# A change to a kernel

A Trainium2 kernel in raw Bass. Each change is traced through the code before it is run; then its result is given, and at the end why.

## The inputs

The reference program's inputs, by name, type and shape:

~~~text
L0_attn_x: float32 [8, 256, 128]
L0_attn_wave_w: float32 [16, 128]
L0_attn_wave_b: float32 [16]
L0_attn_kernel_w: float32 [512, 128]
L0_attn_kernel_b: float32 [512]
L0_attn_out_w: float32 [128, 128]
L0_ffn_ln_g: float32 [128]
L0_ffn_ln_b: float32 [128]
L0_ffn_abel_w: float32 [128, 128]
L0_ffn_abel_b: float32 [128]
L0_ffn_gate_w_moe: float32 [128, 8]
L0_ffn_gate_b_moe: float32 [8]
L0_ffn_w1: float32 [8, 128, 512]
L0_ffn_b1: float32 [8, 512]
L0_ffn_w2: float32 [8, 512, 128]
L0_ffn_b2: float32 [8, 128]
L0_ffn_gens: float32 [3, 128, 128]
L0_ffn_mix_w: float32 [256, 1]
L0_ffn_mix_b: float32 [1]
L1_attn_qkv_w: float32 [384, 128]
L1_attn_qkv_b: float32 [384]
L1_attn_proj_w: float32 [128, 128]
L1_attn_proj_b: float32 [128]
L1_ffn_Wg: float32 [128, 8]
L1_ffn_W1: float32 [8, 128, 256]
L1_ffn_W2: float32 [8, 128, 256]
L1_ffn_W3: float32 [8, 256, 128]
~~~

## The kernel

This version passes the check below. Parts that the changes do not touch are left out, as marked.

~~~python
from contextlib import ExitStack
import concourse.bass as bass
from concourse import mybir
F32 = mybir.dt.float32
F32R = mybir.dt.float32r
U32 = mybir.dt.uint32
ALU = mybir.AluOpType
ACT = mybir.ActivationFunctionType
AX = mybir.AxisListType.X
P = 128
B, L, C = 8, 256, 128
TOK = B * L
NT = TOK // P
H0, D0, BINS, TAPS = 8, 16, 64, 32
R8 = 8
A32 = L // R8
GB = 4
NBLK = L // R8 + 1
VW = NBLK * R8
AW = VW + R8
# ... lines 21 to 46 left out
def bc(ap, axis, n):
    d = [list(x) for x in ap.ap]
    d.insert(axis, [0, n])
    return bass.AP(ap.tensor, ap.offset, d)
def build(nc, x_tok, x_T, x_conv, kw, kbias, outwT, head_rows, cst, edges, ident_d, ln_gb, abel_w, abel_b, gate_w, gate_b,
# ... lines 52 to 54 left out
        def sb(name, shape, dt=F32):
            return ctx.enter_context(nc.sbuf_tensor(name, shape, dt))
# ... lines 57 to 69 left out
    with top:
        sb, _, _ = alloc(top)
# ... lines 72 to 74 left out
        sT = sb("sT", [P, TOK])
# ... lines 76 to 82 left out
        edges_s = psb("edges_s", [P, R8, NE_])
# ... lines 84 to 89 left out
        with ExitStack() as ctx:
# ... lines 91 to 106 left out
            def _(sp):
                start_at_one(sp)
                for dst, src in ((kw_s, kw), (kb_s, kbias), (ident, ident_d), (cst_s, cst), (edges_s, edges)):
                    sp.dma_start(dst[:], src).then_inc(loaded, 16)
                with sp.Fori(0, NT // 2) as r:
                    for u in range(2):
                        sp.wait_ge(mm[u], 1 + r)
                        sp.dma_start(xs[u][:], x_conv[bass.ds(r * 2 + u, 1), :, :].rearrange("o c p -> (o c) p"))\
# ... lines 115 to 130 left out
            def _(act):
                with act.Fori(0, NT // 2) as r:
                    for u in range(2):
                        act.wait_ge(k_out[u], 1 + r + 1)
                        act.dma_start(kd[bass.ds(r * 2 + u, 1), :, :].rearrange("o p n -> (o p) n"), kst[u][:])\
# ... lines 136 to 146 left out
            def _(v):
                v.wait_ge(loaded, 1 + 80)
                with v.Fori(0, NT // 2) as r:
                    for u in range(2):
                        v.wait_ge(mm[u], 1 + r + 1)
                        nc.vector.tensor_tensor(wave[:, bass.ds(r * 2 + u, 1), :], bc(wps[u][:, 0:16], 1, 1),
# ... lines 153 to 157 left out
                nc.vector.memset(sT[:, 0:1], 0.0).then_inc(wave_done, 1)
# ... lines 159 to 170 left out
        with ExitStack() as ctx:
# ... lines 172 to 190 left out
            def _(pool):
                nc.gpsimd.memset(ea[:, :, 1].rearrange("p n h s -> p n (h s)"), 2.0)
                for r in range(R8):
                    part = cnt[:, pair(r), :]
                    nc.gpsimd.tensor_tensor(part, bc(edges_s[:, r, :], 1, 2 * H0), bc(param(O0, r), 2, NE_),
                                            ALU.subtract).then_inc(raw_half, 1)
                    pool.wait_ge(raw_half, r + 1)
                    nc.gpsimd.tensor_tensor(part, part, bc(param(INV, r), 2, NE_), ALU.mult).then_inc(raw_ready, 1)
                for r in range(R8):
                    pool.wait_ge(nl_ready, r + 1)
                    for side in range(2):
                        for g in range(2):
                            rows = slice((2 * r + g) * H0, (2 * r + g + 1) * H0)
                            last = nc.gpsimd.tensor_tensor(dls[:, 2 * r + g, side], nls[:, side, rows, 1:],
                                                           nls[:, side, rows, 0:W1], ALU.subtract)
# ... lines 206 to 208 left out
            def _(v):
# ... lines 210 to 233 left out
                assert SQUARINGS == R8
# ... lines 235 to 240 left out
                                                            gp2[:, half, 0:384], ALU.mult, ALU.add))
                    counts(step)
                n += 1
                v.wait_ge(pe_done, n)
                link(nc.vector.tensor_tensor(r01[:], gp[:, 0, 0:P], Y[:, 0, :], ALU.add))
                link(nc.vector.tensor_tensor(r01[:], r01[:], Y[:, 1, :], ALU.add))
                n += 1
                v.wait_ge(pe_done, n)
                link(nc.vector.tensor_copy(r01T[:], gp[:, 1, 0:P]))
                n += 1
                v.wait_ge(pe_done, n)
                link(nc.vector.tensor_tensor(rot[:], gp2[:, 0, 0:P], r01[:], ALU.add))
                link(nc.vector.tensor_tensor(rot[:], rot[:], Y[:, 2, :], ALU.add))
                link(nc.vector.tensor_tensor(rot[:], rot[:], ident[:], ALU.add))
                whole = lambda k: par[:, k].rearrange("p n h -> p (n h)")
                for side, add, cmp, lim in ((0, 0.0, ALU.is_ge, float(TAPS)), (1, -1.0, ALU.is_le, 0.0)):
                    count = cnt[:, :, BINS + 1 + side:BINS + 2 + side].rearrange("p n e -> p (n e)")
                    edge = bc(edges_s[:, :, BINS + 1 + side:BINS + 2 + side].rearrange("p r e -> p (r e)"), 2, 2 * H0)
                    s0, s1 = sm[:, 0], sm[:, 1]
                    counted(nc.vector.scalar_tensor_tensor(s0, count, add - MAGIC, whole(FR), ALU.add, ALU.mult))
                    counted(nc.vector.tensor_tensor(s1.rearrange("p (r m) -> p r m", r=R8),
                                                    s0.rearrange("p (r m) -> p r m", r=R8), edge, ALU.subtract))
                    counted(nc.vector.tensor_tensor(s1, s1, whole(O0), ALU.add))
                    counted(nc.vector.scalar_tensor_tensor(s1, s1, -1.0, s1, ALU.mult, ALU.max))
                    counted(nc.vector.tensor_scalar(s0, count, lim + MAGIC, 4.0, cmp, ALU.mult))
                    counted(nc.vector.tensor_tensor(
                        ea[:, :, 0, :, side], s1.rearrange("p (n h) -> p n h", n=NT),
                        s0.rearrange("p (n h) -> p n h", n=NT), ALU.add))
            @block.tensor
            def _(pe):
                d = 2
                for k in range(DEGREE, 1, -1):
                    pe.wait_ge(dve, d)
                    for m in range(3):
                        last = nc.tensor.matmul(gp[:, 0, m * P:(m + 1) * P], gs[:, 3 + m, :], Rk[:, m, :],
                                                start=True, stop=True)
                    last.then_inc(pe_done, 1)
                    d += 1
                pe.wait_ge(dve, d)
                for m in range(3):
                    last = nc.tensor.transpose(gp[:, 1, m * P:(m + 1) * P], Rk[:, m, :], ident[:])
                last.then_inc(pe_done, 1)
                d += 2
                for _ in range(SQUARINGS):
                    pe.wait_ge(dve, d)
                    for m in range(3):
                        nc.tensor.matmul(gp2[:, 0, m * P:(m + 1) * P], Y[:, 3 + m, :], Y[:, m, :],
                                         start=True, stop=True)
                    for m in range(3):
                        last = nc.tensor.matmul(gp2[:, 1, m * P:(m + 1) * P], Y[:, m, :], Y[:, 3 + m, :],
                                                start=True, stop=True)
                    last.then_inc(pe_done, 1)
                    d += 2
                pe.wait_ge(dve, d)
                nc.tensor.matmul(gp[:, 0, 0:P], Y[:, 3, :], Y[:, 1, :], start=True, stop=True).then_inc(pe_done, 1)
                d += 2
                pe.wait_ge(dve, d)
                nc.tensor.transpose(gp[:, 1, 0:P], r01[:], ident[:]).then_inc(pe_done, 1)
                d += 1
                pe.wait_ge(dve, d)
                nc.tensor.matmul(gp2[:, 0, 0:P], r01T[:], Y[:, 2, :], start=True, stop=True).then_inc(pe_done, 1)
        gens_ctx.close()
        with ExitStack() as ctx:
            sb, ps, sem = alloc(ctx)
            xn = sb("xn", [P, NT, P])
            XT = sb("XT", [P, TOK])
            ow = sb("ow", [P, P])
            own_rows = sb("own_rows", [P, H0])
            owh = sb("owh", [P, H0, P])
            Ks = [sb(f"Ks{u}", [P, H0, NBLK]) for u in range(2)]
            Kr = [sb(f"Kr{u}", [P, H0, BINS]) for u in range(2)]
            tts = [sb(f"tt{u}", [P, 2, H0, VW]) for u in range(2)]
            cls = [sb(f"cl{u}", [P, 2, H0, VW]) for u in range(2)]
            Ams = [sb(f"Am{u}", [P, H0, AW]) for u in range(2)]
            AT = sb("AT", [P, 2 * H0, P])
            yS = sb("yS", [P, GB, H0, A32])
            dl = sb("dl", [P, 2, H0, W1])
            ends2 = [sb(f"ends{u}", [P, 2, H0]) for u in range(2)]
            eg = sb("eg", [P, H0, 2])
            sm = sb("sm3", [P, 1])
# ... lines 321 to 327 stand in the diff
            yps = ps("yps", [P, GB // 2, 512])
            ops = ps("ops", [P, 512])
            ld, kin = sem("ld"), [sem(f"kin{u}") for u in range(2)]
            owh_set, const_set = sem("owh_set"), sem("const_set")
            t_ready, c_ready, g_ready, a_ready = sem("t_ready"), sem("c_ready"), sem("g_ready"), sem("a_ready")
            tp_ready, at_ready, y_ready, ys_ready = sem("tp_ready"), sem("at_ready"), sem("y_ready"), sem("ys_ready")
            o_ready, o_used, A_ready = sem("o_ready"), sem("o_used"), sem("A_ready")
            dve = sem("g_dve")
            block = ctx.enter_context(nc.Block())
            flat = lambda ap: ap.rearrange("p a h v -> p (a h v)")
            def in_turn(eng, tile):
                tile(0, 0, 0, None)
                with eng.Fori(0, R8 - 1) as k:
                    tile(2 * k + 1, k, 1, (2 * k, k, 0))
                    tile(2 * k + 2, k + 1, 0, (2 * k + 1, k, 1))
                tile(NT - 1, R8 - 1, 1, (NT - 2, R8 - 1, 0))
            @block.sync
            def _(sp):
                start_at_one(sp)
                sp.dma_start(xn[:], x_tok.rearrange("(n p) c -> p n c", p=P)).then_inc(ld, 16)
                sp.dma_start(XT[:], x_T).then_inc(ld, 16)
                sp.dma_start(ow[:], outwT).then_inc(ld, 16)
                sp.dma_start(own_rows[:], head_rows).then_inc(ld, 16)
                def tile(n, r, g, before):
                    if before:
                        sp.wait_ge(A_ready, n)
                    row = H0 * BINS
                    base = kd[0:1, 0:1, 0:1]
                    off = n * (P * row)
                    for b in range(GB):
                        sp.dma_start(
                            Ks[g][b * A32:(b + 1) * A32, :, :],
                            bass.AP(base.tensor, off + b * A32 * row + A32 - 1,
                                    [[row - 1, A32], [BINS, H0], [1, NBLK]])).then_inc(kin[g], 16)
                    sp.dma_start(Kr[g][:].rearrange("p h k -> p (h k)"),
                                 bass.AP(base.tensor, off, [[row, P], [1, row]])).then_inc(kin[g], 16)
                in_turn(sp, tile)
                sp.wait_ge(ld, 1 + 64)
            @block.gpsimd
            def _(pool):
                nc.gpsimd.memset(spare[:], 0.0)
                def numbers(n, g):
                    nc.gpsimd.tensor_copy(map_s[:, g], par[:, INV2:CO + 1, bass.ds(n, 1), :].rearrange(
                        "p k a h -> p k (a h)")).then_inc(map_set, 1)
                    pool.wait_ge(map_set, 1 + n + 1)
                    nc.gpsimd.tensor_tensor(spare[:, g:g + 1], spare[:, g:g + 1], spare[:, g:g + 1], ALU.add)
                    for h in range(H0):
                        for odd in range(2):
                            last = nc.gpsimd.tensor_scalar(tts[g][:, odd, h, :], cst_s[:, 0:VW],
                                                           map_s[:, g, 0, h:h + 1], map_s[:, g, 1 + odd, h:h + 1],
                                                           ALU.mult, ALU.add)
                    last.then_inc(t_ready, 1)
                def takes_wait(g):
                    nc.gpsimd.tensor_tensor(spare[:, g:g + 1], spare[:, g:g + 1], spare[:, g:g + 1], ALU.add)
                def tile(n, r, g, before):
                    if not (isinstance(n, int) and n == NT - 1):
                        pool.wait_ge(A_ready, 1 + n)
                        numbers(n + 1, 1 - g)
                    Am = Ams[g]
                    pool.wait_ge(w_ready, 1 + n + 1)
                    if before:
                        pool.wait_ge(tp_ready, n)
                    takes_wait(g)
                    nc.gpsimd.tensor_tensor(
                        Am[:, :, bass.ds(r, VW)].rearrange("p h (c q) -> p h c q", q=R8),
                        tts[g][:, 0].rearrange("p h (c q) -> p h c q", q=R8),
                        bc(Ks[g][:], 3, R8), ALU.mult).then_inc(A_parts, 1)
                    pool.wait_ge(A_parts, 1 + 2 * n + 1)
                    takes_wait(g)
# ... lines 397 to 403 stand in the diff
                    nc.gpsimd.tensor_tensor(ab, ab, ends2[g][:].rearrange("p s h -> p h s"), ALU.subtract)\
                        .then_inc(A_ready, 1)
                numbers(0, 0)
                for u in range(2):
                    nc.gpsimd.memset(Ams[u][:].rearrange("p h v -> p (h v)"), 0.0)
                nc.gpsimd.memset(eg[:, :, 0:1], 1.0)
                nc.gpsimd.memset(eg[:, :, 1:2], -1.0).then_inc(const_set, 1)
                pool.wait_ge(const_set, 1 + 1)
                in_turn(pool, tile)
            @block.scalar
            def _(act):
                def transposed(n, r, g):
                    act.wait_ge(tp_ready, 1 + n + 1)
                    act.wait_ge(y_ready, 1 + n)
                    for k in range(4):
                        last = nc.scalar.copy(AT[:, 4 * k:4 * k + 4, :].rearrange("p a b -> p (a b)"), tp[k][:])
                    last.then_inc(at_ready, 1)
                def mixed(n, r, g):
                    act.wait_ge(y_ready, 1 + n + 1)
                    act.wait_ge(o_ready, 1 + n)
                    for k in range(GB // 2):
                        last = nc.scalar.copy(yS[:, 2 * k:2 * k + 2].rearrange("p b h a -> p (b h a)"), yps[:, k, :])
                    last.then_inc(ys_ready, 1)
# ... lines 427 to 435 stand in the diff
                            act.wait_ge(g_ready, 1 + 2 * n + 2)
                        last = nc.scalar.activation(
# ... lines 438 to 452 stand in the diff
                pe.wait_ge(ld, 1 + 64)
                with pe.Fori(0, R8) as r:
                    for g in range(2):
                        n = r * 2 + g
                        pe.wait_ge(A_ready, 1 + n + 1)
                        pe.wait_ge(at_ready, 1 + n)
                        for k in range(4):
                            for j in range(4):
                                h, jc = (4 * k + j) // 2, j % 2
                                last = nc.tensor.transpose(tp[k][:, j * P:(j + 1) * P],
                                                           Ams[g][:, h, R8 + jc * P:R8 + (jc + 1) * P], ident[:])
                        last.then_inc(tp_ready, 1)
                        pe.wait_ge(at_ready, 1 + n + 1)
                        pe.wait_ge(ys_ready, 1 + n)
                        for b in range(GB):
                            for jc in range(2):
                                last = nc.tensor.matmul(
                                    yps[:, b // 2, (b % 2) * L:(b % 2 + 1) * L], xn[:, (g * GB + b) * 2 + jc, :],
                                    AT[:].rearrange("p (h j) t -> p j h t", j=2)[:, jc, :, b * A32:(b + 1) * A32],
                                    start=(jc == 0), stop=(jc == 1))
                        last.then_inc(y_ready, 1)
                        pe.wait_ge(ys_ready, 1 + n + 1)
                        pe.wait_ge(o_used, 1 + n)
                        for h in range(H0):
                            last = nc.tensor.matmul(ops[:, 0:P], owh[:, h, :], yS[:, :, h, :],
                                                    start=(h == 0), stop=(h == H0 - 1))
                        last.then_inc(o_ready, 1)
            @block.vector
            def _(v):
                v.wait_ge(ld, 1 + 64)
                PER = 12
# ... lines 484 to 499 stand in the diff
                    for half in range(2):
                        heads = slice(half * H0 // 2, (half + 1) * H0 // 2)
                        c, t = (x[:, :, heads, :].rearrange("p a h v -> p a (h v)") for x in (cl, tt_))
                        link(nc.vector.tensor_scalar(c, c, float(TAPS // 2 - 1), MAGIC, ALU.min, ALU.add))
                        nc.vector.scalar_tensor_tensor(c, c, MAGIC, t, ALU.subtract, ALU.subtract)\
                            .then_inc(g_ready, 1)
                    v.wait_ge(kin[g], 1 + (r + 1) * 80)
                    kr = Kr[g][:, :, 0:W1]
                    kr = bass.AP(kr.tensor, kr.offset, [list(kr.ap[0]), [A32 - 1, 2], [BINS, H0], [1, W1]])
                    link(nc.vector.tensor_tensor(dl[:], dls[:, bass.ds(n, 1)].rearrange("p a s h e -> p (a s) h e"),
                                                 kr, ALU.mult))
                    link(nc.vector.tensor_reduce(ends[:].rearrange("p s h -> p (s h)"),
                                                 dl[:].rearrange("p s h e -> p (s h) e"), AX, ALU.add))
                    link(nc.vector.tensor_tensor(dW[:, :, 1:], Ks[g][:, :, 0:NBLK - 1], Ks[g][:, :, 1:],
                                                 ALU.subtract))
                    v.wait_ge(a_ready, 1 + n + 1)
                    if before is None:
                        v.wait_ge(const_set, 1 + 1)
                    ta = tt_[:, :, :, bass.ds(R8 - r, 1)]
                    tg = cl[:, 0, :, bass.ds(R8 - r, 1)]
                    d4 = [list(x) for x in ta.ap]
                    d3 = [list(x) for x in tg.ap]
                    nc.vector.memset(sm[:], 0.0)
                    link(nc.vector.tensor_copy(bass.AP(ta.tensor, ta.offset, d4[:-1] + [[L - 1, 2]]),
                                               ea[:, bass.ds(n, 1)].rearrange("p a k h s -> p (a k) h s")))
                    nc.vector.memset(sm[:], 0.0)
                    link(nc.vector.tensor_copy(bass.AP(tg.tensor, tg.offset, d3[:-1] + [[L - 1, 2]]), eg[:]))
                    blk = lambda t: t[:].rearrange("p a h (c q) -> p (a h c) q", q=R8)[:, :, 0:1]\
                        .rearrange("p c q -> p (c q)")
                    q1f, q2f = (t[:].rearrange("p a h c -> p (a h c)") for t in (q1, q2))
# ... lines 530 to 546 stand in the diff
        xT_all = sb("xT_all", [P, TOK])
        return finish(nc, top, alloc, start_at_one, ident, ones_row, eps_t, sT, rot, xs_all, xT_all, ln_gb, abel_w, abel_b, gate_w, gate_b,
                      w1, b1, w2, b2, mix_w, mix_b, wqkv, bqkv, wv, bv, proj_w, proj_b, wg, w31, w32, w33, out)
def finish(nc, top, alloc, start_at_one, ident, ones_row, eps_t, sT, rot, xs_all, xT_all, ln_gb, abel_w, abel_b, gate_w, gate_b,
           w1, b1, w2, b2, mix_w, mix_b, wqkv, bqkv, wv, bv, proj_w, proj_b, wg, w31, w32, w33, out):
    def norm_link(link, v, src, dst, mv, stats, std, sqrt_go, sqrt_done, n, count, done=None, parts=1):
        for t in range(count):
            ins = nc.vector.bn_stats(stats[:, t, :], src[:, t, :])
        link(ins)
        one = lambda k: stats[:, 0:count, k:k + 1]
        link(nc.vector.tensor_tensor(mv[:, 0:count, 0:1], one(1), one(4), ALU.add))
        link(nc.vector.tensor_tensor(one(0), one(1), one(4), ALU.subtract))
        link(nc.vector.tensor_tensor(one(2), one(2), one(5), ALU.add))
        link(nc.vector.scalar_tensor_tensor(one(0), one(0), C / 4.0, one(0), ALU.mult, ALU.mult))
        link(nc.vector.tensor_scalar(mv[:, 0:count, 0:1], mv[:, 0:count, 0:1], 0.5, None, ALU.mult))
        nc.vector.tensor_tensor(mv[:, 0:count, 1:2], one(2), one(0), ALU.add).then_inc(sqrt_go, 1)
        v.wait_ge(sqrt_done, 1 + n + 1)
        link(nc.vector.reciprocal(std[:, 0:count], std[:, 0:count]))
        for t in range(count):
            ins = nc.vector.tensor_scalar(dst[:, t, :], src[:, t, :], mv[:, t, 0:1], std[:, t:t + 1],
                                          ALU.subtract, ALU.mult)
            if done is not None and (t + 1) % (count // parts) == 0:
                ins.then_inc(done, 1)
        if done is None:
            link(ins)
    def route_link(link, v, lg_ps, lg, m8, i8, i8f, dd, wd, it8, exp_go, exp_done, bias=None):
        if bias is None:
            link(nc.vector.tensor_copy(lg[:], lg_ps))
        else:
            link(nc.vector.tensor_tensor(lg[:], lg_ps, bc(bias, 1, NT), ALU.add))
        for t in range(NT):
            ins = nc.vector.max(m8[:, t, :], lg[:, t, :])
        link(ins)
        for t in range(NT):
            ins = nc.vector.max_index(i8[:, t, :], m8[:, t, :], lg[:, t, :])
        link(ins)
        link(nc.vector.tensor_copy(i8f[:], i8[:, :, 0:2]))
        nc.vector.tensor_tensor(dd[:, :, 0:1], m8[:, :, 1:2], m8[:, :, 0:1], ALU.subtract).then_inc(exp_go, 1)
        v.wait_ge(exp_done, 1 + 1)
        link(nc.vector.tensor_scalar(dd[:, :, 1:2], dd[:, :, 0:1], 1.0, None, ALU.add))
        link(nc.vector.reciprocal(dd[:, :, 1:2], dd[:, :, 1:2]))
        link(nc.vector.tensor_tensor(dd[:, :, 0:1], dd[:, :, 0:1], dd[:, :, 1:2], ALU.mult))
        for t in range(NT):
            nc.vector.tensor_scalar(wd[:, t, :], it8[:], i8f[:, t, 0:1], dd[:, t, 1:2], ALU.is_equal, ALU.mult)
            last = nc.vector.tensor_scalar(lg[:, t, :], it8[:], i8f[:, t, 1:2], dd[:, t, 0:1],
                                           ALU.is_equal, ALU.mult)
        link(last)
        link(nc.vector.tensor_tensor(wd[:], wd[:], lg[:], ALU.add))
    flat2 = lambda ap: ap.rearrange("p a b -> p (a b)")
    sb, _, _ = alloc(top)
    wqk = sb("wqk", [P, 2, 4, P])
    bqk = sb("bqk", [P, 2, 4])
    lo_bias = sb("lo_bias", [P, 2, 4])
    lo_row = sb("lo_row", [P, 2])
    wvs = sb("wvs", [P, C])
    bvr = sb("bvr", [1, C])
    pw = sb("pw", [P, C])
    pbr = sb("pbr", [1, C])
    with ExitStack() as ctx:
        sb, ps, sem = alloc(ctx)
        w1s = sb("w1s", [P, E, DF])
        w2s = sb("w2s", [P, E, 4, C])
        b1s = sb("b1s", [P, E * 4])
        b2s = sb("b2s", [E, C])
        aw = sb("aw", [P, C])
        abr = sb("abr", [1, C])
        gw = sb("gw", [P, E])
        gbr = sb("gbr", [P, E])
        gb = sb("gb", [P, 2])
        mixs = sb("mixs", [P, 2, C])
        mb = sb("mb", [P, 1])
        it8 = sb("it8", [P, E])
        x1 = sb("x1", [P, NT, C])
        xh = sb("xh", [P, NT, C])
        xnT = sb("xnT", [P, TOK])
        w1h, w1l = sb("w1h", [P, E, DF], F32R), sb("w1l", [P, E, DF], F32R)
        xnh, xnl = sb("xnh", [P, TOK], F32R), sb("xnl", [P, TOK], F32R)
        stats = sb("stats", [P, NT, 6])
        mv = sb("mv", [P, NT, 2])
        std = sb("std", [P, NT])
# ... lines 627 to 657 left out
        def _(sp):
            start_at_one(sp)
            for dst, src in ((w1s[:], w1.rearrange("e d f -> d e f")),
# ... lines 661 to 664 left out
                sp.dma_start(dst, src).then_inc(wl, 16)
            for dst, src in ((wqk[:].rearrange("p a b c -> p (a b c)"), wqkv),
# ... lines 667 to 669 left out
                sp.dma_start(dst, src).then_inc(weights_in, 16)
# ... lines 671 to 673 left out
        def _(pool):
# ... lines 675 to 678 left out
            nc.gpsimd.tensor_tensor(flat2(w1l[:]), flat2(w1s[:]), flat2(w1h[:]).bitcast(F32), ALU.subtract)\
                .then_inc(w_low, 1)
            for b in range(NT // TC):
                part = slice(b * CH, (b + 1) * CH)
                pool.wait_ge(x_high, 1 + b + 1)
                nc.gpsimd.tensor_tensor(xnl[:, part], xnT[:, part], xnh[:, part].bitcast(F32), ALU.subtract)\
# ... lines 685 to 688 left out
        def _(pe):
            pe.wait_ge(begun, 1)
            for t in range(NT):
                last = nc.tensor.transpose(bank(t), sT[:, t * P:(t + 1) * P], ident[:])
# ... lines 693 to 711 left out
            with pe.Fori(0, TOK // CH) as q:
                def up(e):
                    for k in range(4):
# ... lines 715 to 719 left out
                        for w, x in ((w1h, xnh), (w1h, xnl), (w1l, xnh)):
                            last = nc.tensor.matmul(hps[m % 2], w[:, e, k * P:(k + 1) * P], x[:, bass.ds(q * CH, CH)],
# ... lines 722 to 760 left out
        def _(act):
# ... lines 762 to 768 left out
            nc.scalar.copy(flat2(w1h[:]), flat2(w1s[:])).then_inc(w_high, 1)
            for b in range(NT // TC):
                act.wait_ge(xn_ready, 1 + b + 1)
                nc.scalar.copy(xnh[:, b * CH:(b + 1) * CH], xnT[:, b * CH:(b + 1) * CH]).then_inc(x_high, 1)
# ... lines 773 to 787 left out
            for b in range(NT // TC):
                nc.scalar.copy(wT[:, b * CH:(b + 1) * CH], wide[0:E, b, :]).then_inc(wT_ready, 1)
            for b in range(NT // TC):
                act.wait_ge(tp_m, 1 + b + 1)
                nc.scalar.copy(moeT[:, b * CH:(b + 1) * CH], wide[:, b, :]).then_inc(moeT_ready, 1)
# ... lines 793 to 795 left out
            for b in range(NT // TC):
                act.wait_ge(tp_y, 1 + b + 1)
                nc.scalar.copy(xT_all[:, b * CH:(b + 1) * CH], wide[:, b, :]).then_inc(x2T_done, 1)
            act.wait_ge(x2T_done, 1 + NT // TC)
        @block.vector
        def _(v):
# ... lines 802 to 817 left out
            with v.Fori(0, TOK // CH) as q:
                linked = loop_link(dve_loop, v, q, E * (TC - 1))
                for e in range(E):
                    v.wait_ge(e_ready, 1 + q * E + e + 1)
                    for t in range(TC):
                        tile = bass.ds(q * TC + t, 1)
# ... lines 824 to 847 left out
            link(nc.vector.tensor_tensor(flat2(nona[:]), flat2(nona[:]), flat2(abel[:]), ALU.subtract))
# ... lines 849 to 857 left out
    sb, _, _ = alloc(top)
# ... lines 859 to 863 left out
    with ExitStack() as ctx:
        sb, ps, sem = alloc(ctx)
        xb = sb("xb", [P, L])
        hi = [sb(f"hi{u}", [P, 2, L], F32R) for u in range(2)]
        qf = [sb(f"qf{u}", [P, 4, L], F32R) for u in range(2)]
        kf = [sb(f"kf{u}", [P, 4, L], F32R) for u in range(2)]
# ... lines 870 to 872 left out
        pt = [sb(f"pt{u}", [P, 2, L]) for u in range(4)]
# ... lines 874 to 876 left out
        oT = sb("oT", [P, L])
# ... lines 878 to 887 left out
        o_ready, ot_ready, oT_done, pj_ready, pj_used = (sem(k) for k in ("o_ready5", "ot_ready", "oT_done",
# ... lines 889 to 903 left out
        def _(sp):
            start_at_one(sp)
            for dst, src in ((wgs[:], wg), (wa[:], w31.rearrange("e d f -> d e f")),
                             (wb[:], w32.rearrange("e d f -> d e f")),
                             (wc[:], w33.rearrange("e (k f) d -> f e k d", f=P))):
                sp.dma_start(dst, src).then_inc(ffn1_in, 16)
            sp.wait_ge(ffn1_in, 1 + 64)
        @block.gpsimd
        def _(pool):
# ... lines 913 to 918 left out
            with pool.Fori(0, B) as b:
                pool.wait_ge(proj_ready, 1 + PJ * b)
                nc.gpsimd.tensor_copy(xb[:], xT_all[:, bass.ds(b * L, L)]).then_inc(staged, 1)
# ... lines 922 to 926 left out
            for low, high, whole in ((wal, wah, wa), (wbl, wbh, wb)):
                nc.gpsimd.tensor_tensor(flat2(low[:]), flat2(whole[:]), flat2(high[:]).bitcast(F32), ALU.subtract)
        @block.tensor
        def _(pe):
            pe.wait_ge(begun5, 1)
            def project(b, i, which, pair, waits=True):
                pe.wait_ge(proj_used, PJ * b + i) if waits else None
                for j in range(2):
                    g = 2 * pair + j
                    last = nc.tensor.matmul(qk_ps[i % 2][:, j * L:(j + 1) * L], wqk[:, which, g, :], xb[:],
                                            start=True, stop=(i < 4))
                    if i >= 4:
                        for t in range(2):
                            last = nc.tensor.matmul(qk_ps[i % 2][:, j * L + t * P:j * L + (t + 1) * P],
# ... lines 941 to 943 left out
            def scores(b, u, h, out_ps, stat, mov, ready):
                rows = slice(32 * (h % 4), 32 * (h % 4) + 32)
                for t in range(2):
                    last = nc.tensor.matmul(out_ps[h % 2][:, t * L:(t + 1) * L],
# ... lines 948 to 950 left out
            def values(b, u, h):
# ... lines 952 to 956 left out
                for tk in range(2):
                    last = nc.tensor.matmul(o_ps[g // 2][slot, (g % 2) * L:(g % 2 + 1) * L], va[u][:, tk, h, :],
# ... lines 959 to 961 left out
            def batch(b, u, before):
                if b is not None:
                    pe.wait_ge(staged, 1 + b + 1)
                    if before is not None:
                        pe.wait_ge(o_ready, 1 + before)
# ... lines 967 to 998 left out
                if before is not None:
# ... lines 1000 to 1002 left out
                    for t in range(2):
                        for g in range(4):
                            last = nc.tensor.transpose(qk_ps[t][:, g * P:(g + 1) * P],
                                                       os_[:, g // 2, (g % 2) * L + t * P:(g % 2) * L + (t + 1) * P],
                                                       ident[:])
                    last.then_inc(ob_ready, 1)
                    pe.wait_ge(o_ready, 1 + before + 1)
# ... lines 1010 to 1013 left out
                    for t in range(2):
                        nc.tensor.matmul(tail_ps[:, L + t * C:L + (t + 1) * C], oT[:, t * P:(t + 1) * P], pw[:],
                                         start=True, stop=False)
                        last = nc.tensor.matmul(tail_ps[:, L + t * C:L + (t + 1) * C], ones_row[:], pbr[:],
# ... lines 1018 to 1021 left out
        def _(act):
            act.wait_ge(begun5, 1)
            def high(b, i, which, pair):
                act.wait_ge(proj_ready, 1 + PJ * b + i + 1)
                for j in range(2):
                    g = 2 * pair + j
                    last = nc.scalar.activation(hi[i % 2][:, j, :], qk_ps[i % 2][:, j * L:(j + 1) * L], ACT.Identity,
                                                bias=lo_bias[:, which, g:g + 1], scale=lo_row[:, which:which + 1])
                last.then_inc(hi_ready, 1)
            def batch(b, u, before):
# ... lines 1032 to 1034 left out
                if before is not None:
# ... lines 1036 to 1042 left out
                    for j in range(2):
                        last = nc.scalar.copy(os_[:, j, :], o_ps[j][:])
# ... lines 1045 to 1050 left out
        def _(v):
            v.wait_ge(begun5, 1)
            v.wait_ge(pool_set, 1 + 4)
            def split(b, i, u, which, pair):
                v.wait_ge(hi_ready, 1 + PJ * b + i + 1)
                dst = (qf, kf)[which][u]
                for j in range(2):
                    g = 2 * pair + j
                    last = nc.vector.scalar_tensor_tensor(dst[:, g, :], qk_ps[i % 2][:, j * L:(j + 1) * L],
                                                          bqk[:, which, g:g + 1], hi[i % 2][:, j, :].bitcast(F32),
                                                          ALU.add, ALU.subtract)
                last.then_inc(proj_used, 1)
            def batch(b, u, before):
# ... lines 1064 to 1084 left out
                if before is not None:
# ... lines 1086 to 1095 left out
                    last.then_inc(o_ready, 1)
                    v.wait_ge(ot_ready, 1 + before + 1)
                    nc.vector.tensor_copy(oT[:], tail_ps[:, 0:L]).then_inc(oT_done, 1)
                    v.wait_ge(pj_ready, 1 + before + 1)
                    x2 = xs_all[:, bass.ds(before * 2, 2), :]
                    nc.vector.tensor_tensor(x2, tail_ps[:, L:L + 2 * C].rearrange("p (t c) -> p t c", t=2), x2, ALU.add)\
                        .then_inc(pj_used, 1)
            in_turn(v, batch)
    with ExitStack() as ctx:
        sb, ps, sem = alloc(ctx)
# ... lines 1106 to 1128 left out
        S = {k: sem(k) for k in names}
# ... lines 1130 to 1139 left out
        def _(pool):
            nc.gpsimd.iota(it8[:], pattern=[[1, E]], base=0, channel_multiplier=0,
                           allow_small_or_imprecise_dtypes=True).then_inc(S["it8_set"], 1)
            for b in range(NT // TC):
                part = slice(b * CH, (b + 1) * CH)
                pool.wait_ge(S["x_high6"], 1 + b + 1)
                nc.gpsimd.tensor_tensor(xcl[:, part], xc[:, part], xch[:, part].bitcast(F32), ALU.subtract)\
                    .then_inc(S["x_low6"], 1)
        @block.tensor
        def _(pe):
# ... lines 1150 to 1161 left out
            with pe.Fori(0, TOK // CH) as q:
                def up(e):
                    for k in range(2):
                        pe.wait_ge(S["hid_done"], 1 + q * 16 + 2 * e + k - 1) if e + k >= 1 else \
                            pe.wait_ge(S["hid_done"], 1 + q * 16)
                        for dst, high, low, ready in ((h_ps[k], wah, wal, S["h_ready6"]),
                                                      (g_ps[k], wbh, wbl, S["g_ready6"])):
                            for i, (w, x) in enumerate(((high, xch), (high, xcl), (low, xch))):
                                last = nc.tensor.matmul(dst, w[:, e, k * P:(k + 1) * P], x[:, bass.ds(q * CH, CH)],
# ... lines 1171 to 1186 left out
        def _(act):
# ... lines 1188 to 1193 left out
            for b in range(NT // TC):
                act.wait_ge(S["staged6"], 1 + b + 1)
                nc.scalar.copy(xch[:, b * CH:(b + 1) * CH], xc[:, b * CH:(b + 1) * CH]).then_inc(S["x_high6"], 1)
# ... lines 1197 to 1207 left out
        def _(v):
# ... lines 1209 to 1218 left out
            with v.Fori(0, TOK // CH) as q:
# ... lines 1220 to 1229 left out
                def combine(e):
                    v.wait_ge(S["e_ready6"], 1 + q * E + e + 1)
                    for t in range(TC):
                        tile = bass.ds(q * TC + t, 1)
# ... lines 1234 to 1248 left out
def kernel(**inputs):
# ... lines 1250 to 1258 left out
    ar["x_conv"] = x.reshape(2, GB, A32, R8, C).transpose(3, 0, 4, 1, 2).reshape(NT, C, P)
# ... lines 1260 to 1267 left out
    cst[:, :VW] = np.arange(VW) - R8
    cst[:, VW] = R8 * (np.arange(P) % A32)
    ar["cst"] = cst
    edges = np.zeros((P, R8, NE_), f32)
    edges[:, :, :BINS + 1] = np.arange(BINS + 1) * R8 - L
    edges[:, :, 0], edges[:, :, BINS] = -1e6, 1e6
    pos = R8 * (np.arange(P) % A32)[:, None] + np.arange(R8)[None, :]
    edges[:, :, BINS + 1] = -pos
    edges[:, :, BINS + 2] = L - 1 - pos
# ... lines 1277 to 1313 left out
    return r.results[0]["out_0"].reshape(B, L, C)
~~~

## The check

Each version is built for the chip and then run in the instruction-level simulator with its race detector on. The run must end, and the outputs must be finite and agree with the reference within bounds. A version can fail by a data race, a semaphore race, a deadlock, NaN or inf, wrong values, a read of memory that it has not written, or a refusal by the build. The simulator fills memory that was never written with NaN and refuses most reads of bytes that still belong to an earlier tile. The race detector takes semaphore waits and drains, with what follows from them, as order. Queue order serves between TensorE's matmuls and transposes, except in the row-tile case below; on another engine it does not order a compute instruction's write after an earlier compute instruction's read, whatever the distance. It also counts as data races, when nothing orders them, two engines on one PSUM bank and 32-partition quadrant, reads included; two matmuls from different row tiles of one tiling mode into one bank and quadrant; and two Pool instructions in which different Q7 cores both read or both write the same 16 partitions, the cores being counted from each operand's start partition. A wait on an engine's compute instruction covers its earlier compute instructions. Most reads of SBUF or PSUM bytes last written under another tensor's name are refused, padding included.

## Change 1, to the kernel above

~~~diff
--- before.py
+++ after.py
@@ -321,7 +321,7 @@
             map_s = sb("map_s", [P, 2, 3, H0])
             spare = sb("spare", [P, 2])
             map_set, w_ready, A_parts = sem("map_set"), sem("w_ready"), sem("A_parts")
-            q1 = sb("q1", [P, 2, H0, NBLK])
+            q1s = [sb(f"q1{u}", [P, 2, H0, NBLK]) for u in range(2)]
             q2 = sb("q2", [P, 2, H0, NBLK])
             dW = sb("dW", [P, H0, NBLK])
             tp = [ps(f"tp{k}", [P, 512]) for k in range(4)]
@@ -397,7 +397,7 @@
                     a8 = Am[:, :, bass.ds(r + R8, 1)]
                     d3 = [list(x) for x in a8.ap]
                     a8 = bass.AP(a8.tensor, a8.offset, d3[:-1] + [[R8, NBLK - 1]])
-                    nc.gpsimd.tensor_tensor(a8, a8, q1[:, 1, :, 1:], ALU.add).then_inc(A_parts, 1)
+                    nc.gpsimd.tensor_tensor(a8, a8, q1s[g][:, 1, :, 1:], ALU.add).then_inc(A_parts, 1)
                     pool.wait_ge(A_parts, 1 + 2 * n + 2)
                     ab = Am[:, :, R8:R8 + 1]
                     ab = bass.AP(ab.tensor, ab.offset, [list(x) for x in ab.ap][:-1] + [[L - 1, 2]])
@@ -427,9 +427,12 @@
                 def clamp(n, g):
                     act.wait_ge(t_ready, 1 + n + 1)
                     nc.scalar.activation(flat(cls[g][:]), flat(tts[g][:]), ACT.Relu).then_inc(c_ready, 1)
+                def output(n, r, g):
+                    act.wait_ge(o_ready, 1 + n + 1)
+                    dst = sT[:, g * GB * L:(g + 1) * GB * L].rearrange("p (b a e) -> p b a e", b=GB, e=R8)
+                    nc.scalar.copy(dst[:, :, :, bass.ds(r, 1)].rearrange("p b a e -> p b (a e)"),
+                                   ops[:, 0:P].rearrange("p (b a) -> p b a", b=GB)).then_inc(o_used, 1)
                 def tile(n, r, g, before):
-                    if before:
-                        transposed(*before)
                     act.wait_ge(g_ready, 1 + 2 * n + 1)
                     for h in range(H0):
                         if h == H0 // 2:
@@ -438,15 +441,19 @@
                             tts[g][:, :, h, :], cls[g][:, :, h, :], ACT.Abs,
                             scale=par[:, F2, bass.ds(n, 1), h:h + 1].rearrange("p a b -> p (a b)"))
                     last.then_inc(a_ready, 1)
+                    if before:
+                        transposed(*before)
                     if not (isinstance(n, int) and n == NT - 1):
                         act.wait_ge(A_ready, 1 + n)
                         clamp(n + 1, 1 - g)
                     if before:
                         mixed(*before)
+                        output(*before)
                 clamp(0, 0)
                 in_turn(act, tile)
                 transposed(NT - 1, R8 - 1, 1)
                 mixed(NT - 1, R8 - 1, 1)
+                output(NT - 1, R8 - 1, 1)
             @block.tensor
             def _(pe):
                 pe.wait_ge(owh_set, 1 + 1)
@@ -484,16 +491,8 @@
                 for h in range(H0):
                     last = nc.vector.tensor_scalar(owh[:, h, :], ow[:], own_rows[:, h:h + 1], None, ALU.mult)
                 last.then_inc(owh_set, 1)
-                def add_residual(n, r, g):
-                    v.wait_ge(o_ready, 1 + n + 1)
-                    dst = sT[:, g * GB * L:(g + 1) * GB * L].rearrange("p (b a e) -> p b a e", b=GB, e=R8)
-                    src = XT[:, g * GB * L:(g + 1) * GB * L].rearrange("p (b a e) -> p b a e", b=GB, e=R8)
-                    nc.vector.tensor_tensor(
-                        dst[:, :, :, bass.ds(r, 1)].rearrange("p b a e -> p b (a e)"),
-                        src[:, :, :, bass.ds(r, 1)].rearrange("p b a e -> p b (a e)"),
-                        ops[:, 0:P].rearrange("p (b a) -> p b a", b=GB), ALU.subtract).then_inc(o_used, 1)
                 def tile(n, r, g, before):
-                    tt_, cl, ends = tts[g], cls[g], ends2[g]
+                    tt_, cl, ends, q1 = tts[g], cls[g], ends2[g], q1s[g]
                     link = loop_link(dve, v, n, PER)
                     pr = lambda k: par[:, k, bass.ds(n, 1), :].rearrange("p a h -> p (a h)")
                     v.wait_ge(c_ready, 1 + n + 1)
@@ -530,17 +529,15 @@
                     link(nc.vector.tensor_scalar(q1f, blk(tt_), 1.0, -1.0, ALU.min, ALU.add))
                     link(nc.vector.scalar_tensor_tensor(q2f, blk(cl), 0.0, q1f, ALU.is_lt, ALU.mult))
                     link(nc.vector.tensor_tensor(q1[:, 0], q2[:, 0], q2[:, 1], ALU.add))
-                    v.wait_ge(A_ready, 1 + n)
                     link(nc.vector.tensor_tensor(q1[:, 1, :, 1:], q1[:, 0, :, 1:], dW[:, :, 1:], ALU.mult))
                     tE = tt_[:, 0].rearrange("p h v -> p (h v)")
                     tO = tt_[:, 1].rearrange("p h v -> p (h v)")
                     link(nc.vector.tensor_scalar(tO, tO, 1.0, -2.0, ALU.min, ALU.add))
                     nc.vector.scalar_tensor_tensor(tE, tE, 1.0, tO, ALU.min, ALU.add).then_inc(w_ready, 1)
-                    if before:
-                        add_residual(*before)
                     assert link.state[0] == PER, link.state[0]
                 in_turn(v, tile)
-                add_residual(NT - 1, R8 - 1, 1)
+                v.wait_ge(o_used, 1 + NT)
+                nc.vector.tensor_tensor(sT[:], XT[:], sT[:], ALU.subtract)
         par_ctx.close()
         sb, _, _ = alloc(top)
         xs_all = sb("xs_all", [P, NT, P])
~~~

### Trace

1. Hunks in order.
 - `q1` becomes `q1s`, two tensors of `[P, 2, 8, 33]` F32.
 - Pool's `a8` addition reads `q1s[g]`.
 - ACT gains `output`: it waits `o_ready`, reads PSUM `ops`, writes strided `sT` and increments `o_used`.
 - In ACT's `tile`, `transposed(*before)` moves behind the Abs loop. `output(*before)` follows `mixed(*before)`, and one more call follows the loop.
 - DVE loses `add_residual`. Its `tile` binds `q1 = q1s[g]`.
 - DVE loses `v.wait_ge(A_ready, 1 + n)`. One whole-tensor `XT - sT` follows `wait_ge(o_used, 1 + NT)`.

2. Space and names. Each q1 takes 2·8·33·4 = 2112 bytes, so the growth is 2112 bytes. Parts of the resident set are left out, so no total can be formed. The names `q10` and `q11` match no other printed name. PSUM stays at four `tp` banks, two `yps` and one `ops`, seven of eight.

3. Does DVE overwrite `q1s[g]` while Pool still reads it? DVE tile n first writes it at `q1f`. The same buffer's previous reader is Pool's `a8` addition in tile n-2. DVE tile n opened with `v.wait_ge(c_ready, 1 + n + 1)`. That increment is from `clamp(n)`, issued in ACT's tile n-1 after `act.wait_ge(A_ready, 1 + (n-1))`. The value n means n-1 Pool tiles complete, namely 0 to n-2. For n=2, `c_ready` 4 needs `A_ready` 2, so tile 0 is finished. For n=9 it needs 9, so tiles 0 to 7. For n=15 it needs 15, so tiles 0 to 13. The removed wait guarded tile n-1, which now holds the other buffer.

4. What else hung on the removed wait? DVE can now finish tile n while Pool is still inside tile n-1.
 - `ends2[g]`: the last reader is Pool tile n-2, covered as in step 3.
 - `dW`, `q2` and `dl` are touched by DVE alone, with linked uses.
 - `tts[g]`: the final tE/tO writes of tile n. Pool tile n-1 reads `tts[1-g]`, and the tile n-2 reader is covered by step 3. Pool's own `numbers(n, g)` write reaches DVE by `t_ready`, clamp and `c_ready`.
 - `w_ready` may be one ahead of Pool, but Pool's wait is a threshold and one engine makes the increments in order. At n=4 Pool waits for 6. A value of 7 means tile 5 is also done, in the other buffers.

5. Can the next refill overtake DVE's readers? `numbers(n+1, 1-g)` follows `A_ready` 1+n, so Pool tile n-1 is complete. That tile had waited for `w_ready` 1+n, which DVE increments on its last use of `tts[1-g]` and after its reads of `cls[1-g]`. The clamp of `cls[1-g]` has the same `A_ready` wait. SP's refill of `Ks[g]` and `Kr[g]` waits `A_ready` n, hence Pool tile n-2 and DVE's reads before `w_ready` of n-2. These chains never used the DVE wait.

6. The moved Abs loop. In tile n it formerly ran after a `tp_ready` wait. It writes `tts[g]` heads and reads `cls[g]`. Its inputs come through `g_ready` 1+2n+1 and 1+2n+2. The second-half heads are still read by DVE during the first wait, but the `h == H0 // 2` test puts the second wait before them. Pool's older read of `tts[g]` is covered through `t_ready`. The lost `tp_ready` wait protected only `tp`, and `transposed` still carries it.

7. Does `transposed` in its new place leave AT or tp exposed? For n-1 it waits `tp_ready` n+1 and `y_ready` n. The latter says that PE's matmuls of tile n-2 have read AT. PE writes `tp` again only after `at_ready` 1+n. For yS, `mixed(n-1)` waits `o_ready` n, so the ops matmuls of n-2 are done. Both buffers stay guarded.

8. Deadlock, since ACT now carries the residual copy.
 - n=0: Abs(0) needs `g_ready`, which DVE gives after `clamp(0)`. Then `A_ready` 1 is already met, and `clamp(1)` needs `numbers(1)` from Pool's tile 0, which Pool issues before waiting for `w_ready`.
 - n=1: Abs(1) runs without PE. `transposed(0)` needs `tp_ready` 2, from PE after Pool tile 0 and `w_ready` 2, which DVE gives after Abs(0). Then comes `clamp(2)` with `A_ready` 2. `mixed(0)` needs `y_ready` 2, which PE gives after `at_ready` 2. `output(0)` needs `o_ready` 2. PE waits for `ys_ready` 2, just incremented by `mixed(0)`, and `o_used` 1.
 - n=9: `output(8)` needs `o_ready` 10. PE tile 8 needs `ys_ready` 10, from `mixed(8)` ahead of it in the queue, and `o_used` 9, from `output(7)` in ACT tile 8.
 - Pool tile n waits `tp_ready` n, which covers PE tiles to n-2. Those need `at_ready` n-1, incremented in ACT tile n-2. No cycle appears.
 - Tail: tile 15 omits the clamp and does `output(14)`. Afterwards come `transposed`, `mixed` and `output` for 15: `tp_ready` 17, `y_ready` 17, `o_ready` 17. The final `o_used` is 17.

9. DVE's tail waits `1 + NT` = 17. There are 15 calls with `before` plus one after the loop, 16 increments above the start of one. It is met exactly once every copy is complete, and above the start of one ACT alone increments `o_used`.

10. Is the bank of `ops` shared unsafely? PE writes it after `o_used` 1+n, and ACT reads it after `o_ready`. The last matmul carries that increment, which is completion, as the Trainium skill's PSUM page asks. DVE no longer touches PSUM here, so the ACT/DVE collision that page describes cannot arise.

11. Legality and shape of the copy. The output is `[P, 4, 32]` with innermost step 8, and the input is `[P, 4, 32]` from contiguous PSUM. Both are F32, and ScalarE may read PSUM and write SBUF. `r` and `g` come from `before`: `(2k, k, 0)` and `(2k+1, k, 1)`, so the old index is preserved.

12. Is all of `sT` written before the whole read? Each call covers 128 columns at residue r in half g. Sixteen distinct (g, r) pairs cover 2048. The DVE `memset(sT[:, 0:1])` belongs to an earlier block and the same tensor. Successive ACT writes are disjoint and are also separated by `o_used`, PE and `o_ready`.

13. The final expression. Old: XT minus ops. New: `sT = ops`, then `XT - sT`, the same fp32 subtraction. XT has landed by `ld` 65. In and out are the same addresses, and fp32 `tensor_tensor` runs at 1×, so the split-port overlap hazard does not apply. It has no increment. The next reader is PE's transpose in a later block. Block-end ordering is not printed as code, but the removed final call's increment had no waiter in the printed lines either, and no printed line weakens that boundary.

14. `PER = 12` and the assertion: `add_residual` held no `link`, and the `q1` links keep their number. The tE write is unlinked as before, and the next tile begins on the other `cl`, so nothing new adjoins it.

15. No fault was found. The riskiest access is DVE's rewrite of `q1s[g]` against Pool's read two tiles back, closed by `act.wait_ge(A_ready, 1 + n)` ahead of `clamp(n + 1, 1 - g)` and then `c_ready`. The second is the in-place `sT` subtraction, closed by `v.wait_ge(o_used, 1 + NT)`. What remains is the SBUF total and the unseen block boundary. The forecast is a pass.

Verdict before the run: it passes the check (chance of passing: 90 in 100).

### Result

The version passed the check.

## Why change 1 passed

A near version failed with a data race:

~~~text
RaceCondition: Single-core race (core 0)
WRITE(q1) without proper synchronization with prior op READ(q1) which is Pool instruction #102, but this WRITE is only synchronized with Pool instructions through #98.
Prior Instruction I-741 :  PL TensorTensor out=[dt.float32@Am0_set+8:[[2176, 128], [272, 8], [8, 32]]] in=[dt.float32@Am0_set+8:[[2176, 128], [272, 8], [8, 32]], dt.float32@q1_set+265:[[528, 128], [33, 8], [1, 32]]] op=AluOpType.add  update:S[A_parts]++1
[cut]
~~~

From that version to this one:

~~~diff
--- before.py
+++ after.py
@@ -322,5 +322,5 @@
             spare = sb("spare", [P, 2])
             map_set, w_ready, A_parts = sem("map_set"), sem("w_ready"), sem("A_parts")
-            q1 = sb("q1", [P, 2, H0, NBLK])
+            q1s = [sb(f"q1{u}", [P, 2, H0, NBLK]) for u in range(2)]
             q2 = sb("q2", [P, 2, H0, NBLK])
             dW = sb("dW", [P, H0, NBLK])
@@ -398,5 +398,5 @@
                     d3 = [list(x) for x in a8.ap]
                     a8 = bass.AP(a8.tensor, a8.offset, d3[:-1] + [[R8, NBLK - 1]])
-                    nc.gpsimd.tensor_tensor(a8, a8, q1[:, 1, :, 1:], ALU.add).then_inc(A_parts, 1)
+                    nc.gpsimd.tensor_tensor(a8, a8, q1s[g][:, 1, :, 1:], ALU.add).then_inc(A_parts, 1)
                     pool.wait_ge(A_parts, 1 + 2 * n + 2)
                     ab = Am[:, :, R8:R8 + 1]
@@ -493,5 +493,5 @@
                 last.then_inc(owh_set, 1)
                 def tile(n, r, g, before):
-                    tt_, cl, ends = tts[g], cls[g], ends2[g]
+                    tt_, cl, ends, q1 = tts[g], cls[g], ends2[g], q1s[g]
                     link = loop_link(dve, v, n, PER)
                     pr = lambda k: par[:, k, bass.ds(n, 1), :].rearrange("p a h -> p (a h)")
@@ -530,5 +530,4 @@
                     link(nc.vector.scalar_tensor_tensor(q2f, blk(cl), 0.0, q1f, ALU.is_lt, ALU.mult))
                     link(nc.vector.tensor_tensor(q1[:, 0], q2[:, 0], q2[:, 1], ALU.add))
-                    v.wait_ge(A_ready, 1 + n)
                     link(nc.vector.tensor_tensor(q1[:, 1, :, 1:], q1[:, 0, :, 1:], dW[:, :, 1:], ALU.mult))
                     tE = tt_[:, 0].rearrange("p h v -> p (h v)")
~~~

The riskiest place is DVE's first write of q1 in tile n, `link(nc.vector.tensor_scalar(q1f, ...))`. It covers both halves, while Pool's `a8` addition reads half 1.

In the old kernel one q1 was safe. ACT ran `transposed(*before)` before the Abs loop, and its `tp_ready` 1+n wait implies PE's `A_ready` 1+n, so Pool tile n-1 was complete. That reached DVE through `a_ready`, which it awaits before q1f.

Change 1 moves `transposed` behind the Abs loop, so `a_ready` no longer carries this. The near version has that order with a single q1. Its `v.wait_ge(A_ready, 1 + n)` stands after the q1f write, too late. The message reports a WRITE(q1) against the Pool read at `q1_set+265`. The write is likely q1f, since the `q1[:, 0]` write misses half 1 and the `q1[:, 1]` write follows the wait.

With `q1s[g]` the last Pool reader is tile n-2. `act.wait_ge(A_ready, 1 + n)` before `clamp(n + 1, 1 - g)`, then `c_ready`, puts it before DVE's tile. The deciding rule, from the check and the message, is that a write must be ordered after the earlier read on another engine by semaphore waits or drains, with what follows from them. The chip itself was not run.

The trace in hindsight. The forecast was right. Step 3 decided it: `c_ready` 1+n+1 implies `A_ready` n, hence Pool tiles 0 to n-2, the last reader of `q1s[g]`.

Step 6 is false: "The lost `tp_ready` wait protected only `tp`". It also ordered Pool tile n-1's q1 read before DVE's q1f, through `a_ready`.

Step 3's "The removed wait guarded tile n-1" is false for the first write: the wait stood after q1f and, of the q1 writes, preceded only the `q1[:, 1]` write.

Steps 2 and 13 left the SBUF total and the block boundary open; the pass settles both for the build and simulator.

To carry over. When a wait is moved behind an engine's signal, list every buffer that other engines reach through that signal, and check whether any remaining wait stands before the first overlapping write, not just before a later one.
